# A change to a kernel

A Trainium2 kernel in raw Bass. Each change is traced through the code before it is run; then its result is given, and at the end why.

## The inputs

The reference program's inputs, by name, type and shape:

~~~text
L0_attn_x: float32 [8, 512, 128]
L0_attn_Wq: float32 [128, 128]
L0_attn_bq: float32 [128]
L0_attn_Wdown: float32 [128, 32]
L0_attn_bdown: float32 [32]
L0_attn_Wup: float32 [32, 256]
L0_attn_bup: float32 [256]
L0_attn_Wout: float32 [128, 128]
L0_attn_bout: float32 [128]
L0_ffn_w_gate: int32 [384, 128]
L0_ffn_w_up: int32 [384, 128]
L0_ffn_w_down: int32 [128, 384]
L1_attn_hormone_vectors: float32 [2, 64]
L1_attn_norm_w: float32 [128]
L1_attn_in_proj_w: float32 [128, 512]
L1_attn_conv_w: float32 [256, 4]
L1_attn_conv_b: float32 [256]
L1_attn_x_proj_w: float32 [256, 96]
L1_attn_dt_proj_w: float32 [64, 256]
L1_attn_dt_proj_b: float32 [256]
L1_attn_A_log: float32 [256, 16]
L1_attn_D: float32 [256]
L1_attn_out_proj_w: float32 [256, 128]
L1_ffn_Wg: float32 [128, 8]
L1_ffn_Ws1: float32 [128, 256]
L1_ffn_Ws3: float32 [128, 256]
L1_ffn_Ws2: float32 [256, 128]
L1_ffn_We1: float32 [8, 128, 256]
L1_ffn_We3: float32 [8, 128, 256]
L1_ffn_We2: float32 [8, 256, 128]
~~~

## The kernel

This version passes the check below. Parts that the changes do not touch are left out, as marked.

~~~python
from contextlib import ExitStack
import numpy as np
import concourse.bass as bass
from concourse import mybir
F32 = mybir.dt.float32
BF16 = mybir.dt.bfloat16
I32 = mybir.dt.int32
U32 = mybir.dt.uint32
ALU = mybir.AluOpType
ACT = mybir.ActivationFunctionType
AX = mybir.AxisListType
B, T, D = 8, 512, 128
TT = T // 128
HALF = TT // 2
H, DH = 16, 8
# ... lines 16 to 36 left out
    def __init__(self, sem, per, by=1):
        self.sem, self.per, self.by = sem, per, by
        self.start = 2 * per * by
    def at(self, b, n=None):
        n = self.per if n is None else n
        return (b + 1) * (self.per * self.by) + n * self.by
def constants():
# ... lines 44 to 48 left out
    scale = 1.0 / np.sqrt(DH)
    q_dim = np.arange(128) % 32 // 4
    rope = np.ascontiguousarray(np.stack([cos[q_dim] * scale, sin[q_dim] * scale, cos, sin], 1)).astype(np.float32)
# ... lines 52 to 88 left out
def program(nc, io, out):
    with ExitStack() as ctx:
        def sem(name):
            return ctx.enter_context(nc.semaphore(name))
        def sb(name, shape, dt=F32):
            return ctx.enter_context(nc.sbuf_tensor(name, shape, dt))
# ... lines 95 to 112 left out
        moe = dict(
# ... lines 114 to 117 left out
            xr=internal("moe_xr", (B, 128, TT, D)), xt=internal("moe_xt", (B, 128, T)), ht=internal("moe_ht", (B, 128, T)))
# ... lines 119 to 124 left out
        begin = dict(begun=sem("begun"), negated=sem("negated"), tapped=sem("tapped"))
        w = dict(win=win, wx=wx, wdt=wdt, wo1=wo1, conv_b=conv_b, dt_b=dt_b, d_skip=d_skip, a_log=a_log, gather=gather, shared=shared_w)
        banks = {n: ctx.enter_context(nc.psum_tensor(n, shape, F32)) for n, shape in
                 (("p_s_du", [128, 2, T]), ("p_k_misc", [128, T]), ("p_acc_o", [128, T]), ("p_a_gu", [128, 2, T]),
                  ("p_eb_y_acc", [128, 2, T]))}
        with ExitStack() as left, ExitStack() as right:
            zero = layer0(nc, ctx, left, right, io, moe, ident, norm_w[:, 0:1], w_loaded, layer1_loads, hold, first, w, banks, begin)
        with ExitStack() as left, ExitStack() as right:
            one = layer1(nc, ctx, left, right, io, moe, out, ident, w_loaded, len(layer1_loads), hold, first, w, banks, begin,
# ... lines 134 to 165 left out
def layer0(nc, outer, left, right, io, moe, ident, norm_w, w_loaded, layer1_loads, hold, first, w, banks, begin):
    def sb(name, shape, dt=F32):
        return left.enter_context(nc.sbuf_tensor(name, shape, dt))
    def early(name, shape, dt=F32):
        return right.enter_context(nc.sbuf_tensor(name, shape, dt, side="right"))
    def count(name, per, by=1):
        return Count(outer.enter_context(nc.semaphore(name)), per, by)
    NX, NT, NV, NP = 4, 3, 3, 8
# ... lines 174 to 218 left out
    wg = sb("wg", [128, FF0])
    wu = sb("wu", [128, FF0])
# ... lines 221 to 225 left out
    xt = sb("xt", [128, NT, T])
# ... lines 227 to 241 left out
    hid = sb("hid", [128, FT0, T])
# ... lines 243 to 254 left out
    p_s, p_k, p_acc, p_a, p_eb = (banks[n] for n in ("p_s_du", "p_k_misc", "p_acc_o", "p_a_gu", "p_eb_y_acc"))
    p_a0, p_a1 = p_a[:, 0], p_a[:, 1]
    spread, a_neg, wtap, ht = (first[n] for n in ("spread", "a_neg", "wtap", "ht"))
    loaded0 = outer.enter_context(nc.semaphore("loaded0"))
    setup = outer.enter_context(nc.semaphore("setup"))
    small_loads = [(ident[:], "c_ident"), (wq[:], "wq"), (wdown[:], "wdown"), (wup[:], "wup"), (wout[:], "wout"),
                   (bq[:], "bq"), (bdown[:], "bdown"), (rope[:], "c_rope"),
                   (sum_d[:], "c_sum_d"), (sum_g[:], "c_sum_g"), (sum_e[:], "c_sum_e"),
                   (wg_i, "wg"), (wu_i, "wu"), (wd_i, "wd"), (over_d_f, "c_over_d"), (spread_f, "c_spread"),
                   (not_below_f, "c_not_below"), (route_c[:], "c_route"), (wgate[:], "wgate"), (norm_w, "norm_w")]
    SETUP = 6
# ... lines 266 to 291 left out
    exp_done = count("exp_done", 1)
# ... lines 293 to 303 left out
    gate_full = count("gate_full0", FT0)
    gated = count("gated0", FT0)
    up_full = count("up_full0", FT0)
    hidden_done = count("hidden_done0", FT0)
# ... lines 308 to 336 left out
    def sync(sp):
# ... lines 338 to 346 left out
        def repeat_q(b):
# ... lines 348 to 355 left out
            if b == 1:
                sp.wait_ge(setup, SETUP)
# ... lines 358 to 373 left out
        def store_pre(b):
            for ready, out_sem, to, tile in ((xr_done, xr_out, moe["xr"], xr), (xt2_copied, xt2_out, moe["xt"], xt2),
# ... lines 376 to 431 left out
    def gpsimd(pool):
# ... lines 433 to 441 left out
        def root(b):
            pool.wait_ge(ln_var.sem, ln_var.at(b))
            pool.wait_ge(ln_done.sem, ln_done.at(b - 1))
            nc.gpsimd.tensor_tensor(rstd[:], ve[:], half[:, 0:TT], ALU.pow).then_inc(ln_rstd.sem, 1)
# ... lines 446 to 459 left out
        def second_root(b):
            pool.wait_ge(pre_stats.sem, pre_stats.at(b))
            nc.gpsimd.tensor_tensor(root2[:], var2[:], half[:].rearrange("p (i t) -> p i t", i=2), ALU.pow).then_inc(pre_root.sem, 1)
        def residual(b):
            pool.wait_ge(pre_done.sem, pre_done.at(b, 1))
            pool.wait_ge(xr_out.sem, xr_out.at(b - 1))
            nc.gpsimd.tensor_tensor(xr[:], x1[:, b % 2], rows[:, TT * (b - 1):TT * b, 0:D], ALU.add).then_inc(xr_done.sem, 1)
        def send(kk, tiles):
            if kk == 0 and tiles[0] == 0:
                pool.wait_ge(route.sem, route.at(1))
                hold(pool)
                pool.wait_ge(zeroed, 16 * 2 * CLEARS)
                hold(pool)
            if kk == 1 and tiles[0] == 0:
                pool.wait_ge(sent[0], 16 * GT)
                nc.gpsimd.tensor_copy(rows[:, 0:GT, D], second[:, 0]).then_inc(second_set.sem, 1)
                pool.wait_ge(second_set.sem, second_set.at(1))
                hold(pool)
            for t in tiles:
                nc.gpsimd.indirect_dma_start(moe["rows"][0], bass.IndirectOffsetOnAxis(ap=position[:, 0, kk, t:t + 1], axis=0),
                                             rows[:, t], None).then_inc(sent[kk], 16)
        def main(layer1):
            begin_sets()
            pool.wait_ge(made, MADE)
# ... lines 484 to 504 stand in the diff
            second_root(B - 1)
            layer1["steps"](1, 0, 1)
            residual(B - 1)
            send(1, range(GT))
        def tail(k):
            if k == 1:
                second_root(B)
            if k == 4:
                residual(B)
        return main, tail
    def scalar(act):
        start(act, [ln_done, pre_done, xt_copied, lat_copied, v_copied, sc_copied, exp_done, part1, part2, gated, xt2_copied, ht2_copied, eg_done])
        def normalize(b):
            act.wait_ge(ln_shift.sem, ln_shift.at(b))
            act.wait_ge(xt_full.sem, xt_full.at(b - 1))
            for t in range(TT):
                ins = nc.scalar.activation(xn[:, t], x[:, -b % NX, t], ACT.Identity, bias=below[:, t:t + 1], scale=rstd[:, t:t + 1])
            ins.then_inc(ln_done.sem, 1)
        def pre_normalize(b):
            act.wait_ge(pre_shift.sem, pre_shift.at(b, 2))
            for t in range(TT):
                ins = nc.scalar.activation(rows[:, TT * (b - 1) + t, 0:D], x1[:, b % 2, t], ACT.Identity, bias=below2[:, 0, t:t + 1],
                                           scale=root2[:, 0, t:t + 1])
# ... lines 528 to 530 left out
            for t in range(TT):
                ins = nc.scalar.activation(xnr[:, t], x1[:, b % 2, t], ACT.Identity, bias=below2[:, 1, t:t + 1], scale=rr[:, t:t + 1])
            ins.then_inc(pre_done.sem, 1)
        def copy_xt(b):
            act.wait_ge(xt_full.sem, xt_full.at(b))
            nc.scalar.activation(xt[:, b % NT], p_a0[:], ACT.Copy).then_inc(xt_copied.sem, 1)
        def copy_latent(b):
            act.wait_ge(lat_full.sem, lat_full.at(b))
            nc.scalar.activation(lat[0:LAT], p_a0[0:LAT], ACT.Identity, bias=bdown[:, 0:1]).then_inc(lat_copied.sem, 1)
        def copy_v(b):
            act.wait_ge(v_full.sem, v_full.at(b))
            if b > NV:
                act.wait_ge(weighed.sem, weighed.at(b - NV))
            nc.scalar.activation(v[:, b % NV], p_a0[:], ACT.Copy).then_inc(v_copied.sem, 1)
        def copy_scores(b, j):
            act.wait_ge(scored.sem, scored.at(b, 2 * j + 2))
            act.wait_ge(part3.sem, part3.at(b - 1))
            nc.scalar.activation(sc[:, j], p_s[:, j], ACT.Copy).then_inc(sc_copied.sem, 1)
        def exponentials(b):
            act.wait_ge(shifted.sem, shifted.at(b))
            act.wait_ge(den_full.sem, den_full.at(b - 1))
            act.wait_ge(rest1.sem, rest1.at(b - 1))
            nc.scalar.activation(ex[:], p_s[:], ACT.Exp).then_inc(exp_done.sem, 1)
        def first_part(b):
            act.wait_ge(exp_done.sem, exp_done.at(b))
            act.wait_ge(stacked.sem, stacked.at(b - 1))
            nc.scalar.activation(ex_part[:, 0], ex[:], ACT.Copy).then_inc(part1.sem, 1)
        def second_part(b):
            act.wait_ge(rest1.sem, rest1.at(b))
            nc.scalar.activation(ex_part[:, 1], ex_rest[:], ACT.Copy).then_inc(part2.sem, 1)
        def gate(b, f):
# ... lines 562 to 568 stand in the diff
            nc.scalar.activation(xt2[:], p_acc[:], ACT.Copy).then_inc(xt2_copied.sem, 1)
        def copy_ht2(b):
            act.wait_ge(pre_full.sem, pre_full.at(b, 2))
            act.wait_ge(ht2_out.sem, ht2_out.at(b - 1))
            nc.scalar.activation(ht2[:], p_acc[:], ACT.Copy, scale=norm_w).then_inc(ht2_copied.sem, 1)
        def exp_gates(b):
            act.wait_ge(pre_full.sem, pre_full.at(b, 3))
            i = TT * (b - 1)
            nc.scalar.activation(eg[:, i:i + TT], p_acc[:, 0:TT * E].rearrange("p (t e) -> p t e", e=E), ACT.Exp, scale=-1.0)\
                .then_inc(eg_done.sem, 1)
        def main(layer1):
            normalize(1)
            act.wait_ge(loaded0, 16 * n_small)
            act.wait_ge(made, MADE)
            copy_xt(1)
            copy_latent(1)
            copy_v(1)
            normalize(2)
            copy_xt(2)
            copy_latent(2)
            for b in range(1, B + 2):
                new, old, pre, last, after = b <= B, 1 < b, b > 2, b == B, b == B + 1
                if last:
# ... lines 592 to 597 stand in the diff
                    pre_normalize(b - 2)
                    copy_xt2(b - 2)
                if new:
                    copy_scores(b, 0)
                if pre:
                    copy_ht2(b - 2)
                    exp_gates(b - 2)
                if new:
                    copy_scores(b, 1)
                if last:
                    layer1["gated"](1, 0)
                    layer1["gated"](1, 1)
                if after:
                    layer1["first_part"](1, 0)
                    layer1["first_part"](1, 1)
                    layer1["second_part"](1, 0)
                    layer1["second_part"](1, 1)
                    layer1["convolved"](2, 1)
                if b < B:
                    copy_v(b + 1)
                if new:
                    exponentials(b)
                    first_part(b)
                if last:
                    layer1["copy_xd"](1)
                if b == 3:
# ... lines 624 to 642 stand in the diff
                    layer1["exp_z"](1)
                    layer1["one_more"](1)
                    layer1["log_in"](1)
                if b + 2 <= B:
                    normalize(b + 2)
                    copy_xt(b + 2)
                    copy_latent(b + 2)
        def tail(k):
            if k == 2:
                pre_normalize(B)
            if k == 4:
                copy_xt2(B)
            if k == 5:
                copy_ht2(B)
            if k == 6:
                exp_gates(B)
        return main, tail
    def vector(dve):
        start(dve, [ln_stats, ln_var, ln_shift, turned, products, maxed, lessened, rden_done, weighed, attn_done, hidden_done, x1_done, pre_stats, pre_shift,
                    route])
        def statistics(b):
            i = (b - 1) % NX
            dve.wait_ge(x_in[i].sem, x_in[i].at((b - 1) // NX + 1))
            for t in range(TT):
                ins = nc.vector.bn_stats(stats[:, t], x[:, -b % NX, t])
            ins.then_inc(ln_stats.sem, 1)
            dve.wait_ge(ln_stats.sem, ln_stats.at(b, 1))
            hold(dve)
            for t in range(TT):
                ins = nc.vector.bn_aggr(mv[:, t], stats[:, t])
            ins.then_inc(ln_stats.sem, 1)
            dve.wait_ge(ln_stats.sem, ln_stats.at(b, 2))
            nc.vector.tensor_scalar(ve[:], mv[:, :, 1], EPS, None, ALU.add).then_inc(ln_var.sem, 1)
        def shift_mean(b):
            dve.wait_ge(ln_rstd.sem, ln_rstd.at(b))
            dve.wait_ge(ln_done.sem, ln_done.at(b - 1))
            nc.vector.scalar_tensor_tensor(below[:], mv[:, :, 0], -1.0, rstd[:], ALU.mult, ALU.mult).then_inc(ln_shift.sem, 1)
        def rope_q(b):
            dve.wait_ge(q_full.sem, q_full.at(b, 1))
            dve.wait_ge(turned.sem, turned.at(b - 1))
            nc.vector.scalar_tensor_tensor(turn[:], p_a0[:], bq[:, 0:1], rope[:, 0], ALU.add, ALU.mult).then_inc(turned.sem, 1)
            dve.wait_ge(q_full.sem, q_full.at(b, 2))
            nc.vector.scalar_tensor_tensor(p_a1[:], p_a1[:], bq[:, 1:2], rope[:, 1], ALU.add, ALU.mult).then_inc(turned.sem, 1)
            dve.wait_ge(turned.sem, turned.at(b, 2))
            dve.wait_ge(rq_out.sem, rq_out.at(b - 1))
            nc.vector.tensor_tensor(rq[:], turn[:], p_a1[:], ALU.add).then_inc(turned.sem, 1)
        def rope_k(b):
            dve.wait_ge(q_full.sem, q_full.at(b, 3))
            dve.wait_ge(turned.sem, turned.at(b, 3))
            nc.vector.tensor_tensor(turn[:], p_a0[:], rope[:, 2], ALU.mult).then_inc(turned.sem, 1)
            dve.wait_ge(q_full.sem, q_full.at(b, 4))
            nc.vector.tensor_tensor(p_a1[:], p_a1[:], rope[:, 3], ALU.mult).then_inc(turned.sem, 1)
            dve.wait_ge(turned.sem, turned.at(b, 5))
            dve.wait_ge(products.sem, products.at(b - 1))
            nc.vector.tensor_tensor(p_k[:], turn[:], p_a1[:], ALU.add).then_inc(turned.sem, 1)
# ... lines 698 to 702 left out
            nc.vector.tensor_tensor(score_prod[:, i % 2], qb[:, i], p_k[:].unsqueeze(1).to_broadcast([128, 4, T]), ALU.mult)\
                .then_inc(products.sem, 1)
        def scores_of(j):
            return (p_a0 if j else p_a1)[:].rearrange("p (t h g) -> p t h g", t=TT, g=H)
        def maximum(b, j):
            dve.wait_ge(sc_turned.sem, sc_turned.at(b, j + 1))
            dve.wait_ge(lessened.sem, lessened.at(b - 1, j + 1))
            nc.vector.tensor_reduce(negmax[:, j], scores_of(j), AX.X, ALU.max, negate=True).then_inc(maxed.sem, 1)
        def less_maximum(b, j):
            dve.wait_ge(maxed.sem, maxed.at(b, j + 1))
            nc.vector.tensor_tensor(sc[:, j].rearrange("p (t h g) -> p t h g", t=TT, g=H), scores_of(j),
                                    negmax[:, j].unsqueeze(3).to_broadcast([128, TT, H // 2, H]), ALU.add)\
                .then_inc(lessened.sem, 1)
        def value_products(b, n):
            if n == 0:
                dve.wait_ge(v_copied.sem, v_copied.at(b))
            dve.wait_ge(eb_full.sem, eb_full.at(b, n + 1))
            if n % 4 == 0:
                e = n // 4
                dve.wait_ge(valued.sem, valued.at(b, e - 1) if e >= 2 else valued.at(b - 1, e + 3))
            nc.vector.tensor_tensor(value_prod[:, n % NP], p_eb[:, n % 2], v[:, b % NV], ALU.mult).then_inc(weighed.sem, 1)
# ... lines 724 to 730 stand in the diff
            dve.wait_ge(rden_done.sem, rden_done.at(b))
            dve.wait_ge(acc_full.sem, acc_full.at(b - 1))
            nc.vector.tensor_tensor(attn[:], p_acc[:], rden[:], ALU.mult).then_inc(attn_done.sem, 1)
        def denominators(b):
            dve.wait_ge(attn_done.sem, attn_done.at(b - 1))
            hold(dve)
            dve.wait_ge(den_full.sem, den_full.at(b))
            hold(dve)
            nc.vector.reciprocal(rden[:], p_a1[:]).then_inc(rden_done.sem, 1)
        def add_up(b):
            dve.wait_ge(acc_full.sem, acc_full.at(b))
            dve.wait_ge(biased.sem, biased.at(b))
            dve.wait_ge(xr_done.sem, xr_done.at(b - 2))
            dve.wait_ge(pre_done.sem, pre_done.at(b - 2))
            nc.vector.tensor_tensor(x1[:, b % 2], p_acc[:].rearrange("p (t d) -> p t d", t=TT), x[:, -b % NX], ALU.add)\
                .then_inc(x1_done.sem, 1)
        def pre_statistics(b):
            dve.wait_ge(x1_done.sem, x1_done.at(b))
            dve.wait_ge(pre_root.sem, pre_root.at(b - 1))
            for t in range(TT):
                ins = nc.vector.bn_stats(stats[:, t], x1[:, b % 2, t])
# ... lines 752 to 839 left out
                after(28 + 2 * i)
            nc.vector.tensor_tensor(passed[:], tile_end[:].unsqueeze(1).to_broadcast([128, NTILE, E]),
                                    tile_ramp.unsqueeze(2).to_broadcast([128, NTILE, E]), ALU.is_le).then_inc(route.sem, 1)
            after(31)
            with nc.allow_low_precision("counts up to 8 are exact"):
                nc.vector.tensor_reduce(tile_expert[:, grp], passed[:], AX.X, ALU.add).then_inc(route.sem, 1)
        def main(layer1):
            statistics(1)
            shift_mean(1)
            statistics(2)
            dve.wait_ge(loaded0, 16 * n_small)
            nc.vector.tensor_copy(wg[:], wg_i).then_inc(setup, 1)
            nc.vector.tensor_copy(wu[:], wu_i).then_inc(setup, 1)
            nc.vector.tensor_copy(wd[:].rearrange("p f d -> p (f d)"), wd_i).then_inc(setup, 1)
            nc.vector.tensor_copy(over_d[:].rearrange("p i c -> p (i c)"), over_d_f).then_inc(setup, 1)
            nc.vector.tensor_copy(not_below[:], not_below_f).then_inc(setup, 1)
            nc.vector.tensor_copy(spread[:].rearrange("r i c -> r (i c)"), spread_f).then_inc(setup, 1)
            rope_q(1)
            rope_k(1)
            shift_mean(2)
            for b in range(1, B + 2):
# ... lines 861 to 870 stand in the diff
                    layer1["second_rest"](1, 0)
                if b == 5:
                    dve.wait_ge(w_loaded, 16 * (len(layer1_loads) + 1))
                    dve.wait_ge(begin["begun"], 1)
                    nc.vector.tensor_scalar(a_neg[:], a_neg[:], -1.0, None, ALU.mult).then_inc(begin["negated"], 1)
                    nc.vector.tensor_tensor(wtap[:], wtap[:], w["win"][:, 0:DI].unsqueeze(1).to_broadcast([128, CONV, DI]), ALU.mult)\
                        .then_inc(begin["tapped"], 1)
                if b < B:
                    rope_q(b + 1)
                if new:
                    score_products(b, 2)
                    score_products(b, 3)
                if b < B:
                    rope_k(b + 1)
                if b == B:
                    place(0)
                if old:
                    for n in range(4):
                        value_products(b - 1, n)
                if after:
                    layer1["second_rest"](1, 1)
                    layer1["third_part"](1, 0)
                if new:
                    maximum(b, 0)
# ... lines 895 to 914 stand in the diff
                    choose(0)
                if b == B:
                    layer1["softplus_cut"](1)
                    layer1["softplus_end"](1)
        def tail(k):
            if k == 0:
                pre_statistics(B)
            if k == 2:
                pre_means(B)
            if k == 8:
                choose(1)
            if k == 11:
                place(1)
        return main, tail
    def tensor(pe):
        start(pe, [xt_full, lat_full, q_full, v_full, scored, sc_turned, shifted, den_full, eb_full, valued,
                   gate_full, up_full, acc_full, pre_full, ranked])
        def turn_x(b):
            pe.wait_ge(ln_done.sem, ln_done.at(b))
            if b > 2:
                pe.wait_ge(hidden_done.sem, hidden_done.at(b - 3))
                pe.wait_ge(lessened.sem, lessened.at(b - 2))
            elif b == 2:
                pe.wait_ge(v_copied.sem, v_copied.at(1))
            for t in range(TT):
                ins = nc.tensor.transpose(p_a0[:, bass.ts(t, 128)], xn[:, t], ident[:])
            ins.then_inc(xt_full.sem, 1)
        def latent(b):
            pe.wait_ge(xt_copied.sem, xt_copied.at(b))
            nc.tensor.matmul(p_a0[0:LAT], wdown[:], xt[:, b % NT], start=True, stop=True).then_inc(lat_full.sem, 1)
        def project_q(b):
            pe.wait_ge(lat_copied.sem, lat_copied.at(b))
            nc.tensor.matmul(p_a0[:], wq[:, 0], xt[:, b % NT], start=True, stop=True).then_inc(q_full.sem, 1)
            pe.wait_ge(rden_done.sem, rden_done.at(b - 2))
            nc.tensor.matmul(p_a1[:], wq[:, 1], xt[:, b % NT], start=True, stop=True).then_inc(q_full.sem, 1)
        def project_k(b):
            pe.wait_ge(turned.sem, turned.at(b, 1))
            nc.tensor.matmul(p_a0[:], wup[:, 0], lat[:], start=True, stop=True).then_inc(q_full.sem, 1)
            pe.wait_ge(turned.sem, turned.at(b, 3))
            nc.tensor.matmul(p_a1[:], wup[:, 1], lat[:], start=True, stop=True).then_inc(q_full.sem, 1)
        def project_v(b):
            pe.wait_ge(turned.sem, turned.at(b, 4))
            nc.tensor.matmul(p_a0[:], wup[:, 2], lat[:], start=True, stop=True).then_inc(v_full.sem, 1)
        def sum_scores(b, i):
# ... lines 959 to 964 stand in the diff
            for c in range(4):
                ins = nc.tensor.matmul(p_s[32 * c:32 * c + 32, j], sum_d[:, e], score_prod[:, e, c], start=(e == 0), stop=(e == 1))
            ins.then_inc(scored.sem, 1)
        def turn_scores(b, j):
            pe.wait_ge(sc_copied.sem, sc_copied.at(b, j + 1))
            if j == 0:
                pe.wait_ge(turned.sem, turned.at(min(b + 1, B)))
            else:
                pe.wait_ge(v_copied.sem, v_copied.at(min(b + 1, B)))
                if b == B:
                    pe.wait_ge(hidden_done.sem, hidden_done.at(b - 2))
            for t in range(TT):
                ins = nc.tensor.transpose((p_a0 if j else p_a1)[:, bass.ts(t, 128)], sc[:, j, bass.ts(t, 128)], ident[:])
            ins.then_inc(sc_turned.sem, 1)
        def shift(b, j):
            pe.wait_ge(lessened.sem, lessened.at(b, j + 1))
            for t in range(TT):
                ins = nc.tensor.transpose(p_s[:, j, bass.ts(t, 128)], sc[:, j, bass.ts(t, 128)], ident[:])
            ins.then_inc(shifted.sem, 1)
        def sum_exp(b):
            pe.wait_ge(exp_done.sem, exp_done.at(b))
            if b > 1:
                pe.wait_ge(gated.sem, gated.at(b - 1))
            for j in range(2):
                ins = nc.tensor.matmul(p_a1[64 * j:64 * j + 64], sum_e[:], ex[:, j], start=True, stop=True)
            ins.then_inc(den_full.sem, 1)
        def spread_exp(b, n):
            e, c, j, pair, hh = head(n)
            if n == 0:
                pe.wait_ge(stacked.sem, stacked.at(b))
                if b == 1:
                    pe.wait_ge(setup, SETUP)
            pe.wait_ge(weighed.sem, weighed.at(b, n - 1) if n >= 2 else weighed.at(b - 1, H - 1 + n))
            nc.tensor.matmul(p_eb[:, n % 2], over_d[:, hh], stack[:, j, pair], start=True, stop=True).then_inc(eb_full.sem, 1)
        def sum_values(b, e):
            pe.wait_ge(weighed.sem, weighed.at(b, 4 * e + 4))
            if e == 0:
                pe.wait_ge(x1_done.sem, x1_done.at(b - 1))
                if b > 1:
                    pe.wait_ge(eg_done.sem, eg_done.at(b - 1))
                if b == B - 1:
                    pe.wait_ge(route.sem, route.at(1, 26))
            for c in range(4):
                ins = nc.tensor.matmul(p_acc[32 * c:32 * c + 32], sum_g[:, e], value_prod[:, (4 * e + c) % NP],
# ... lines 1009 to 1029 stand in the diff
            for t in range(TT):
                nc.tensor.matmul(p_acc[:, bass.ts(t, D)], attn[:, bass.ts(t, 128)], wout[:], start=(t == 0), stop=False)
                for f in range(FT0):
                    ins = nc.tensor.matmul(p_acc[:, bass.ts(t, D)], hid[:, f, bass.ts(t, 128)], wd[:, f],
                                           start=False, stop=(t == TT - 1 and f == FT0 - 1))
            ins.then_inc(acc_full.sem, 1)
        def pre_turn(b, i):
            pe.wait_ge(pre_done.sem, pre_done.at(b, i + 1))
            if i:
                pe.wait_ge(xt2_copied.sem, xt2_copied.at(b))
            else:
                pe.wait_ge(x1_done.sem, x1_done.at(b))
                pe.wait_ge(eg_done.sem, eg_done.at(b - 1))
            for t in range(TT):
                ins = nc.tensor.transpose(p_acc[:, bass.ts(t, 128)], xnr[:, t] if i else rows[:, TT * (b - 1) + t, 0:D], ident[:])
            ins.then_inc(pre_full.sem, 1)
        def gate_logits(b):
            pe.wait_ge(ht2_copied.sem, ht2_copied.at(b))
            for t in range(TT):
                ins = nc.tensor.matmul(p_acc[:, bass.ts(t, E)], xt2[:, bass.ts(t, 128)], wgate[:], start=True, stop=True)
            ins.then_inc(pre_full.sem, 1)
        def ranks(grp):
            pe.wait_ge(route.sem, route.at(grp + 1, 15))
            pe.wait_ge(eg_done.sem, eg_done.at(B - 2 if grp == 0 else B))
            for t in range(GT):
                nc.tensor.matmul(p_acc[:, t * E:GT * E], ones[:], mask[:, t].unsqueeze(1).to_broadcast([128, GT - t, E]),
                                 start=(t == 0), stop=False)
            nc.tensor.matmul(p_acc[:, 0:GT * E], not_below[:], mask[:].rearrange("p t e -> p (t e)"), start=False, stop=True)
            nc.tensor.matmul(p_acc[:, GT * E:GT * E + E], ones[:], mask_sum[:], start=True, stop=True).then_inc(ranked.sem, 1)
        def main(layer1):
            pe.wait_ge(loaded0, 16 * n_small)
            pe.wait_ge(made, MADE)
            turn_x(1)
            latent(1)
            project_q(1)
            project_k(1)
            project_v(1)
            turn_x(2)
            latent(2)
            for b in range(1, B + 2):
# ... lines 1070 to 1080 stand in the diff
                    layer1["project_u"](2, 0, (2, 3))
                if new:
                    sum_scores(b, 1)
                if pre:
                    pre_turn(b - 2, 0)
                if b < B:
                    project_k(b + 1)
                if pre:
                    pre_turn(b - 2, 1)
                if new:
                    sum_scores(b, 2)
                if pre:
                    gate_logits(b - 2)
                if b == B:
                    ranks(0)
                if b < B:
                    project_v(b + 1)
                if new:
                    sum_scores(b, 3)
                if last:
                    layer1["project_z"](1, 0)
                if old:
                    spread_exp(b - 1, 2)
                    spread_exp(b - 1, 3)
                if last:
                    layer1["project_z"](1, 1)
                if after:
                    layer1["project_u"](2, 1, (0, 1))
                if new:
                    turn_scores(b, 0)
                    turn_scores(b, 1)
                if old:
                    spread_exp(b - 1, 4)
                    spread_exp(b - 1, 5)
                    sum_values(b - 1, 0)
                if new:
                    shift(b, 0)
                if old:
                    spread_exp(b - 1, 6)
                    spread_exp(b - 1, 7)
                if new:
                    shift(b, 1)
                if last:
                    layer1["x_proj"](1, 0)
# ... lines 1125 to 1148 stand in the diff
                        layer1["project_z"](2, 1)
                    spread_exp(b - 1, 14)
                    spread_exp(b - 1, 15)
                if new:
# ... lines 1153 to 1161 stand in the diff
                    pe.wait_ge(begin["tapped"], 1)
                    pe.wait_ge(exp_done.sem, exp_done.at(b))
                    layer1["project_u"](1, 0, range(CONV))
                    layer1["project_u"](1, 1, range(CONV))
        def tail(k):
            if k == 3:
                pre_turn(B, 0)
            if k == 4:
                pre_turn(B, 1)
            if k == 5:
                gate_logits(B)
            if k == 9:
                ranks(1)
        return main, tail
    done = dict(x1=x1_done, scored=scored, route=route, sent=sent, xr_out=xr_out, xt2_out=xt2_out, ht2_out=ht2_out)
    return dict(sync=sync, gpsimd=gpsimd, scalar=scalar, vector=vector, tensor=tensor, done=done)
def layer1(nc, outer, left, right, io, moe, out, ident, w_loaded, n_loads, hold, first, w, banks, begin, before):
    def sb(name, shape, dt=F32):
        return left.enter_context(nc.sbuf_tensor(name, shape, dt))
    def early(name, shape, dt=F32):
        return right.enter_context(nc.sbuf_tensor(name, shape, dt, side="right"))
# ... lines 1183 to 1186 left out
    NX = 3
# ... lines 1188 to 1194 left out
    xt = early("y_xt", [128, 2, T])
# ... lines 1196 to 1230 left out
    begin["u_taken"] = prep_free
# ... lines 1232 to 1275 left out
    def decay_of(b, k):
        j, h, n = order[k][1], order[k][3], 4 * (b - 1) + k // 8
        if h:
            return steps_of[n % 3][:, bass.ts(j, T)]
        if b == 1:
            return hs[:, k % NA]
        return first_half[n >= QS][:, bass.ts(j, T)]
# ... lines 1283 to 1319 left out
    def sync(sp):
# ... lines 1321 to 1325 left out
        def load_xt(b):
# ... lines 1327 to 1329 left out
            sp.dma_start(xt[:, b % 2], moe["xt"][b - 1]).then_inc(xt_in[b % 2].sem, 16)
# ... lines 1331 to 1342 left out
        def load_weights(j, t):
# ... lines 1344 to 1352 left out
            sp.dma_start(wm[:, r], io["wmoe"][bass.ds(expert, 1)].rearrange("o p c -> p (o c)")).then_inc(wm_in[r].sem, 16)
# ... lines 1354 to 1436 left out
        def batch(b, p, old, new, nxt, tail):
# ... lines 1438 to 1488 left out
    def gpsimd(pool):
# ... lines 1490 to 1512 left out
        def send(kk, t):
# ... lines 1514 to 1521 left out
            nc.gpsimd.indirect_dma_start(moe["rows"][1], bass.IndirectOffsetOnAxis(ap=position[:, 1, kk, t:t + 1], axis=0),
                                         slots[:, GT + t], None).then_inc(sent[kk], 16)
        def fetch(b, kk, t):
# ... lines 1525 to 1535 left out
            nc.gpsimd.indirect_dma_start(xr[:, b - 1, t], None, moe["sums"][grp],
                                         bass.IndirectOffsetOnAxis(ap=position[:, grp, kk, TT * i + t:TT * i + t + 1], axis=0),
                                         compute_op=ALU.add).then_inc(brought[b - 1], 16)
        def batch(b, p, old, new, nxt, tail):
            q = 1 - p
            for k in range(GROUPS):
# ... lines 1542 to 1546 left out
                if old and k == 0 and b <= B:
# ... lines 1548 to 1550 left out
                if old and k == 5 and b <= B:
# ... lines 1552 to 1564 left out
    def scalar(act):
# ... lines 1566 to 1572 left out
        def gated(b, s):
            act.wait_ge(z_done.sem, z_done.at(b - 1))
            copy_out(b, Z0 + s, zr[:, s])
        def silu_u(b, p):
            act.wait_ge(prep_free.sem, prep_free.at(b, U1))
            act.wait_ge(y1_done.sem, y1_done.at(b - 2))
            for s in range(ST):
                nc.scalar.activation(u[p][:, s], ur[:, s], ACT.Silu).then_inc(u_done.sem, 1)
        def silu_z(b, p):
            act.wait_ge(prep_free.sem, prep_free.at(b, Z1))
            act.wait_ge(y_done.sem, y_done.at(b - 2))
            nc.scalar.activation(sz[p][:], zr[:], ACT.Silu).then_inc(z_done.sem, 1)
# ... lines 1585 to 1593 left out
        def exp_z(b):
# ... lines 1595 to 1597 left out
            nc.scalar.activation(ez, az, ACT.Exp, scale=-1.0).then_inc(sp_exp.sem, 1)
# ... lines 1599 to 1612 left out
        def decay(b, k):
# ... lines 1614 to 1616 left out
            if b == 1 and k == 0:
                act.wait_ge(begin["negated"], 1)
# ... lines 1619 to 1631 left out
            nc.scalar.activation(decay_of(b, k), steps_of[n % 3][:, bass.ts(j, T)], ACT.Exp, scale=a_neg[:, g:g + 1]).then_inc(da_done.sem, 1)
# ... lines 1633 to 1638 left out
        def gate(v, j):
            nc.scalar.activation(warm[:], w["conv_b"][:, 0:1], ACT.Silu)
            act.wait_ge(g_full.sem, g_full.at(v))
            act.wait_ge(down_done.sem, down_done.at(v - 1))
            n = size(j)
            nc.scalar.activation(sg[:, 0:n], p_gu[:, 0:n], ACT.Silu).then_inc(g_read.sem, 1)
        def weigh(v, j):
            act.wait_ge(down_done.sem, down_done.at(v))
            act.wait_ge(os_out[j % NO].sem, os_out[j % NO].at(j // NO))
            for i in range(2 * size(j)):
                ins = nc.scalar.activation(os[:, j % NO, i], p_o[:, bass.ts(i, 128)], ACT.Copy, scale=xg[:, j % NX, i, D:D + 1])
            ins.then_inc(os_done.sem, 1)
        def batch(b, p, old, new, nxt, tail):
            q = 1 - p
            for k in range(GROUPS):
# ... lines 1654 to 1665 left out
                for _, j, v in due(b, k, 1):
                    gate(v, j)
# ... lines 1668 to 1670 left out
                if b + 2 <= B:
                    if k in (18, 24):
                        convolved(b + 2, (k - 18) // 6)
                    if k in (27, 30):
                        gated(b + 2, (k - 27) // 3)
# ... lines 1676 to 1695 left out
        return dict(convolved=convolved, gated=gated, silu_u=silu_u, silu_z=silu_z, copy_xd=copy_xd, dt_in=dt_in, exp_z=exp_z,
                    one_more=one_more, log_in=log_in, first_part=first_part, second_part=second_part), main
    def vector(dve):
# ... lines 1699 to 1755 left out
        def batch(b, p, old, new, nxt, tail):
            q = 1 - p
            for k in range(GROUPS):
# ... lines 1759 to 1767 left out
                if old and k == 4:
# ... lines 1769 to 1771 left out
                if old and k == (11 if b == B else 9):
# ... lines 1773 to 1788 left out
    def tensor(pe):
# ... lines 1790 to 1792 left out
        def project_u(b, n, taps):
# ... lines 1794 to 1799 left out
            for k in taps:
                ins = nc.tensor.matmul(bank(b, U0 + n)[:, :], wtap[:, k, bass.ts(n, 128)], ht[:, b % 2, k:k + T], start=(k == 0), stop=(k == CONV - 1))
            if taps[-1] == CONV - 1:
                ins.then_inc(prep_full.sem, 1)
        def project_z(b, n):
# ... lines 1805 to 1808 left out
            nc.tensor.matmul(p_misc[:], w["win"][:, bass.ts(ST + n, 128)], ht[:, b % 2, CONV - 1:], start=True, stop=True)\
# ... lines 1810 to 1816 left out
        def dt_proj(b, s):
            free(b, XD + s)
            nc.tensor.matmul(p_misc[:], w["wdt"][:, bass.ts(s, 128)], xd[0:RDT], start=True, stop=True).then_inc(prep_full.sem, 1)
# ... lines 1820 to 1838 left out
        def turn_pair(j):
# ... lines 1840 to 1847 left out
            for i in range(2 * size(j)):
                ins = nc.tensor.transpose(turned(j)[:, bass.ts(i, 128)], xg[:, j % NX, i, 0:D], ident[:])
            ins.then_inc(xg_turned.sem, 1)
        def gate(v, b, j, t):
            if j is None:
                if t == 0:
                    pe.wait_ge(xt_in[b % 2].sem, xt_in[b % 2].at((b + 1) // 2))
                    pe.wait_ge(half_done.sem, half_done.at(v - 1))
                ins = nc.tensor.matmul(p_gu[:, t], shared[:, bass.ts(t, 128)], xt[:, b % 2], start=True, stop=True)
            elif t < size(j):
                pe.wait_ge(wm_in[(2 * j + t) % NR].sem, wm_in[(2 * j + t) % NR].at(use(j, t)))
                if t == 0:
                    pe.wait_ge(xg_copied.sem, xg_copied.at(j + 1))
                    pe.wait_ge(half_done.sem, half_done.at(v - 1))
                for f in range(FT1):
                    ins = nc.tensor.matmul(p_gu[:, t, bass.ts(f, 256)], wm[:, (2 * j + t) % NR, bass.ts(f, 128)], xgt[:, j % 2, t], start=True, stop=True)
            if t == size(j) - 1:
                ins.then_inc(g_full.sem, 1)
        def up(v, b, j, t):
            if t == 0:
                pe.wait_ge(g_read.sem, g_read.at(v))
            if j is None:
                ins = nc.tensor.matmul(p_gu[:, t], shared[:, FF1 + 128 * t:FF1 + 128 * t + 128], xt[:, b % 2], start=True, stop=True)
            elif t < size(j):
                for f in range(FT1):
                    ins = nc.tensor.matmul(p_gu[:, t, bass.ts(f, 256)], wm[:, (2 * j + t) % NR, FF1 + 128 * f:FF1 + 128 * f + 128], xgt[:, j % 2, t],
# ... lines 1874 to 1876 left out
        def down(v, b, j, t):
            if t == 0:
                pe.wait_ge(half_done.sem, half_done.at(v))
            if j is None:
                if t == 0:
                    pe.wait_ge(res_done.sem, res_done.at(b - 1))
                for i in range(TT):
                    ins = nc.tensor.matmul(p_acc[:, bass.ts(i, D)], sg[:, t, bass.ts(i, 128)],
                                           shared[:, 2 * FF1 + 128 * t:2 * FF1 + 128 * t + 128], start=(t == 0 and i == 0), stop=False)
            elif t < size(j):
# ... lines 1887 to 1889 left out
                for i in range(2):
                    for f in range(FT1):
                        ins = nc.tensor.matmul(p_o[:, bass.ts(2 * t + i, 128)], sg[:, t, 256 * f + 128 * i:256 * f + 128 * i + 128],
# ... lines 1893 to 1895 left out
        def out_proj(b, s):
            pe.wait_ge(y_done.sem, y_done.at(b, s + 1))
            for t in range(TT):
                ins = nc.tensor.matmul(p_acc[:, bass.ts(t, D)], yt[:, s, bass.ts(t, 128)], w["wo1"][:, s], start=False, stop=(s == ST - 1 and t == TT - 1))
            ins.then_inc(acc_full.sem, 1)
        def batch(b, p, old, new, nxt, tail):
            q = 1 - p
            for k in range(GROUPS):
# ... lines 1904 to 1917 left out
                for t in range(2):
                    for c, j, v in due(b, k, t):
                        gate(v, c, j, t)
# ... lines 1921 to 1923 left out
                if old and k == 3:
                    gather_y(b - 1, GROUPS // 4 - 1)
                if old and k == (10 if b == B else 7):
# ... lines 1927 to 1944 left out
def laid_out(i):
# ... lines 1946 to 1962 left out
    return {
# ... lines 1964 to 1971 left out
        "wg": c(a["L0_ffn_w_gate"].T),
        "wu": c(a["L0_ffn_w_up"].T),
# ... lines 1974 to 1995 left out
~~~

## The check

Each version is built for the chip and then run in the instruction-level simulator with its race detector on. The run must end, and the outputs must be finite and agree with the reference within bounds. A version can fail by a data race, a semaphore race, a deadlock, NaN or inf, wrong values, a read of memory that it has not written, or a refusal by the build. The simulator fills memory that was never written with NaN and refuses most reads of bytes that still belong to an earlier tile.

## Change 1, to the kernel above

~~~diff
--- before.py
+++ after.py
@@ -484,21 +484,21 @@
             root(1)
             root(2)
             for b in range(1, B + 1):
-                if 1 <= b - 2:
-                    second_root(b - 2)
                 if b == 1:
                     add_bias(1)
                 if b < B:
                     add_bias(b + 1)
+                if 1 <= b - 2:
+                    second_root(b - 2)
                 if b == B:
                     residual(b - 2)
                     send(0, range(0, 6))
+                if b + 2 <= B:
+                    root(b + 2)
                 first_rest(b)
                 if 1 <= b - 2 and b < B:
                     residual(b - 2)
                 third_part(b)
-                if b + 2 <= B:
-                    root(b + 2)
                 if b == B:
                     send(0, range(6, GT))
             layer1["steps"](1, 0, 0)
@@ -562,7 +562,7 @@
             act.wait_ge(gate_full.sem, gate_full.at(b, f + 1))
             if f == 0:
                 act.wait_ge(acc_full.sem, acc_full.at(b - 1))
-            nc.scalar.activation(hid[:, f], p_a1[:], ACT.Silu, scale=1.0 / 127.0).then_inc(gated.sem, 1)
+            nc.scalar.activation(hid[:, f], p_s[:, 0] if f < 2 else p_a1[:], ACT.Silu, scale=1.0 / 127.0).then_inc(gated.sem, 1)
         def copy_xt2(b):
             act.wait_ge(pre_full.sem, pre_full.at(b, 1))
             act.wait_ge(xt2_out.sem, xt2_out.at(b - 1))
@@ -592,6 +592,9 @@
                     layer1["convolved"](1, 0)
                     layer1["convolved"](1, 1)
                     layer1["silu_u"](1, 0)
+                if old:
+                    gate(b - 1, 0)
+                    gate(b - 1, 1)
                 if after:
                     layer1["convolved"](2, 0)
                 if pre:
@@ -624,19 +627,15 @@
                     act.wait_ge(w_loaded, 16 * (len(layer1_loads) + 1))
                     nc.scalar.activation(a_neg[:], w["a_log"][:], ACT.Exp).then_inc(begin["begun"], 1)
                 if old:
-                    gate(b - 1, 0)
+                    gate(b - 1, 2)
                 if after:
                     layer1["gated"](2, 0)
                 if last:
                     layer1["dt_in"](1, 0)
                 if new:
                     second_part(b)
-                if old:
-                    gate(b - 1, 1)
                 if after:
                     layer1["gated"](2, 1)
-                if old:
-                    gate(b - 1, 2)
                 if last:
                     layer1["dt_in"](1, 1)
                     layer1["silu_z"](1, 0)
@@ -724,7 +723,7 @@
         def hidden(b, f):
             dve.wait_ge(up_full.sem, up_full.at(b, f + 1))
             dve.wait_ge(gated.sem, gated.at(b, f + 1))
-            nc.vector.scalar_tensor_tensor(hid[:, f], p_a0[:], 1.0 / 127.0 ** 2, hid[:, f],
+            nc.vector.scalar_tensor_tensor(hid[:, f], p_s[:, 1] if f < 2 else p_a0[:], 1.0 / 127.0 ** 2, hid[:, f],
                                            ALU.mult, ALU.mult).then_inc(hidden_done.sem, 1)
         def divide(b):
             dve.wait_ge(valued.sem, valued.at(b))
@@ -861,10 +860,14 @@
                 new, old, pre, after = b <= B, 1 < b, b > 2, b == B + 1
                 if new:
                     score_products(b, 0)
+                if old:
+                    hidden(b - 1, 0)
                 if pre:
                     pre_statistics(b - 2)
                 if new:
                     score_products(b, 1)
+                if old:
+                    hidden(b - 1, 1)
                 if pre:
                     pre_means(b - 2)
                 if after:
@@ -895,20 +898,21 @@
                     maximum(b, 1)
                     less_maximum(b, 0)
                     less_maximum(b, 1)
+                if b + 2 <= B:
+                    statistics(b + 2)
                 if old:
                     for n in range(4, H):
                         value_products(b - 1, n)
-                        if n in (8, 11, 14):
-                            hidden(b - 1, (n - 8) // 3)
+                        if n == 9 and b + 2 <= B:
+                            shift_mean(b + 2)
                         if after and n == 7:
                             layer1["third_part"](1, 1)
+                    hidden(b - 1, 2)
                     divide(b - 1)
-                if b + 2 <= B:
-                    statistics(b + 2)
+                elif b + 2 <= B:
+                    shift_mean(b + 2)
                 if new:
                     denominators(b)
-                if b + 2 <= B:
-                    shift_mean(b + 2)
                 if old:
                     add_up(b - 1)
                 if b == B - 1:
@@ -959,6 +963,9 @@
             pe.wait_ge(products.sem, products.at(b, i + 1))
             if i == 0:
                 pe.wait_ge(exp_done.sem, exp_done.at(b - 1))
+                pe.wait_ge(gated.sem, gated.at(b - 1, 2))
+            if i == 2:
+                pe.wait_ge(hidden_done.sem, hidden_done.at(b - 1, 2))
             j, e = divmod(i, 2)
             if b == B and e == 0:
                 pe.wait_ge(begin["u_taken"].sem, begin["u_taken"].at(1, j + 1))
@@ -1009,21 +1016,25 @@
                                        start=(e == 0), stop=(e == 3))
             ins.then_inc(valued.sem, 1)
         def ffn_gate(b, f):
-            if f:
-                pe.wait_ge(gated.sem, gated.at(b, f))
+            if f == 0:
+                pe.wait_ge(exp_done.sem, exp_done.at(b))
+                if b == 1:
+                    pe.wait_ge(setup, SETUP)
+                if b == B - 1:
+                    pe.wait_ge(begin["u_taken"].sem, begin["u_taken"].at(1, 2))
+            elif f == 1:
+                pe.wait_ge(gated.sem, gated.at(b, 1))
             elif b < B:
                 pe.wait_ge(lessened.sem, lessened.at(b + 1, 1))
             else:
                 pe.wait_ge(rden_done.sem, rden_done.at(b))
-            if b == 1 and f == 0:
-                pe.wait_ge(setup, SETUP)
-            nc.tensor.matmul(p_a1[:], wg[:, bass.ts(f, 128)], xt[:, b % NT], start=True, stop=True).then_inc(gate_full.sem, 1)
+            nc.tensor.matmul(p_s[:, 0] if f < 2 else p_a1[:], wg[:, bass.ts(f, 128)], xt[:, b % NT], start=True, stop=True).then_inc(gate_full.sem, 1)
         def ffn_up(b, f):
-            if f:
-                pe.wait_ge(hidden_done.sem, hidden_done.at(b, f))
-            elif b < B:
+            if f == 1:
+                pe.wait_ge(hidden_done.sem, hidden_done.at(b, 1))
+            if f == 2 and b < B:
                 pe.wait_ge(lessened.sem, lessened.at(b + 1))
-            nc.tensor.matmul(p_a0[:], wu[:, bass.ts(f, 128)], xt[:, b % NT], start=True, stop=True).then_inc(up_full.sem, 1)
+            nc.tensor.matmul(p_s[:, 1] if f < 2 else p_a0[:], wu[:, bass.ts(f, 128)], xt[:, b % NT], start=True, stop=True).then_inc(up_full.sem, 1)
         def project_out(b):
             pe.wait_ge(attn_done.sem, attn_done.at(b))
             pe.wait_ge(hidden_done.sem, hidden_done.at(b))
@@ -1070,11 +1081,17 @@
                 new, old, pre, last, after = b <= B, 1 < b, b > 2, b == B, b == B + 1
                 if after:
                     layer1["project_u"](2, 0, (0, 1))
+                if old:
+                    ffn_gate(b - 1, 0)
+                    ffn_up(b - 1, 0)
                 if b < B:
                     project_q(b + 1)
+                if old:
+                    ffn_gate(b - 1, 1)
                 if new:
                     sum_scores(b, 0)
                 if old:
+                    ffn_up(b - 1, 1)
                     spread_exp(b - 1, 0)
                     spread_exp(b - 1, 1)
                 if after:
@@ -1125,24 +1142,20 @@
                 if after:
                     layer1["project_u"](2, 1, (2, 3))
                 if old:
-                    ffn_gate(b - 1, 0)
-                    ffn_up(b - 1, 0)
+                    ffn_gate(b - 1, 2)
                     spread_exp(b - 1, 8)
                     spread_exp(b - 1, 9)
                     sum_values(b - 1, 1)
-                    ffn_gate(b - 1, 1)
+                    ffn_up(b - 1, 2)
                     spread_exp(b - 1, 10)
-                    ffn_up(b - 1, 1)
                     if last:
                         layer1["dt_proj"](1, 0)
                     if after:
                         layer1["project_z"](2, 0)
                     spread_exp(b - 1, 11)
                     spread_exp(b - 1, 12)
-                    ffn_gate(b - 1, 2)
                     spread_exp(b - 1, 13)
                     sum_values(b - 1, 2)
-                    ffn_up(b - 1, 2)
                     if last:
                         layer1["dt_proj"](1, 1)
                     if after:
@@ -1153,9 +1166,11 @@
                     sum_exp(b)
                 if old:
                     sum_values(b - 1, 3)
+                if b + 2 <= B:
+                    turn_x(b + 2)
+                if old:
                     project_out(b - 1)
                 if b + 2 <= B:
-                    turn_x(b + 2)
                     latent(b + 2)
                 if b == B - 1:
                     pe.wait_ge(w_loaded, 16 * (len(layer1_loads) + 1))
~~~

### Trace

1. The hunks, in order.
- Pool main: `add_bias(b + 1)` now precedes `second_root(b - 2)`, and `root(b + 2)` precedes `first_rest(b)` (var2/root2, ve/rstd).
- ACT `gate`: reads `p_s[:, 0]` for f<2, else p_a1.
- ACT main: gates 0 and 1 move to the head of the iteration, and gate 2 stands before `second_part`.
- DVE `hidden`: reads `p_s[:, 1]` for f<2, else p_a0.
- DVE main: hidden 0 and 1 move early and hidden 2 follows the value products. `statistics(b+2)` follows `less_maximum`, and `shift_mean(b+2)` runs at n==9, or directly when b=1.
- PE `sum_scores`: waits on gated and hidden_done are added.
- PE `ffn_gate`/`ffn_up`: new banks and new waits.
- PE main: FFN 0 and 1 are early, FFN 2 keeps a late place, and `turn_x(b+2)` precedes `project_out(b-1)`.

2. Banks. `p_s_du` is [128, 2, 512] fp32, so each index is 2048 bytes, one bank per partition. Does the ACT read of gate 0 collide with the PE write of up 0? They lie in index 0 and index 1, different banks. In `hidden`, the operands are one PSUM tensor and the SBUF tile `hid`. The Trainium skill's PSUM page limits VectorE to one PSUM tensor input, and this respects it.

3. Who last reads p_s before `ffn_gate(b-1, 0)`? Exponentials(b-1) reads both halves. The line `pe.wait_ge(exp_done.sem, exp_done.at(b))`, with argument b-1, covers both. `ffn_up(b-1, 0)` has no wait of its own but follows on PE, so the same wait covers index 1.

4. Iteration B=8: at the end of iteration 7, `project_u(1, 0/1)` writes the bank that `sum_scores` guards with `u_taken.at(1, j+1)`. The call `ffn_gate(7, 0)` meets `if b == B - 1` and waits `u_taken.at(1, 2)`, both halves. ACT reaches `convolved(1,0)`, `convolved(1,1)` ahead of `gate(7,0)`, so that wait is not circular.

5. Second use of each half. `ffn_gate(b-1,1)` waits `gated.at(b-1,1)`, so gate 0 has read index 0. `ffn_up(b-1,1)` waits `hidden_done.at(b-1,1)`, so hidden 0 has read index 1. `sum_scores(b,0)` rewrites index 0 after `gated.at(b-1,2)`. `sum_scores(b,1)` still writes index 0 (divmod(1,2) gives j=0). `sum_scores(b,2)` is the first on index 1 and waits `hidden_done.at(b-1,2)`. Closed.

6. First trip numbers: per=3, start=6. For b=1, `gated.at(0,2)` is 3+2=5 and hidden_done the same, both under the preset 6. For b=2, `gated.at(1,2)` is 8, reached after two gates. The setup wait runs at `ffn_gate(1,0)`, ahead of the first reads of wg and wu.

7. Do FFN 2 accesses to p_a clash? `ffn_gate(b-1,2)` waits `lessened.at(b,1)`: the j=0 scores in p_a1 are consumed. `ffn_up(b-1,2)` waits `lessened.at(b)`: p_a0 is consumed. For argument B, gate 2 waits `rden_done.at(B)`. Up 2 has no wait, but PE already waited lessened(B,2) in `shift(B,1)` and hidden_done(B-1) in `project_out(B-1)`. `sum_exp(b)` waits `gated.at(b-1)`, all three gates, before writing p_a1.

8. `turn_x(b+2)` before `project_out(b-1)`: it writes p_a0 and waits `hidden_done.at(b-1)`, `lessened.at(b)`, `ln_done.at(b+2)`. The last reader, hidden(b-1,2), is covered. `copy_xt(b+2)` overwrites xt slot (b+2)%3, that of b-1; its readers, gate 2 and up 2, are finished once hidden_done(b-1) is full. Can ln_done(b+2) depend on project_out(b-1)? It needs ACT past second_part(b) and ln_shift(b+2), given at n==9. The DVE wait for acc_full(b-1) is in `add_up(b-1)`, later. No cycle.

9. hid reuse: gate(b-1,0) waits acc_full(b-2) when f==0; project_out(b-2) is at the end of PE iteration b-1 and needs nothing from ACT iteration b. Gates 1 and 2 follow on ACT.

10. Head of iteration b=3 as a cycle hunt. PE: gate(2,0), up(2,0), project_q(4), gate(2,1) after ACT gate 0, sum_scores(3,0) after products(3,1), up(2,1) after hidden(2,0). DVE: score_products(3,0), hidden(2,0), pre_statistics(1), score_products(3,1), hidden(2,1), pre_means(1). ACT: gates 0 and 1, then pre_normalize(1), which needs pre_means(1). Every wait points backward, including that of up(2,1).

11. Normalisation, b=1: DVE statistics(3), then through `elif` shift_mean(3), waiting on Pool `root(3)`, which needs ln_var(3) and ln_done(2), both earlier. Middle trip b=4: statistics(6) after less_maximum(4,1), shift_mean(6) at n==9. The buffer mv was last consumed by shift_mean(5), earlier on DVE, and ve by Pool's root(5), whose ln_rstd(5) shift_mean(5) waits for. Last such trip b=6: shift_mean(8); at b=7 neither runs. Each of 3..8 gets exactly one statistics, root and shift_mean.

12. Could `root(b+2)` ahead of `first_rest(b)` lock Pool? It needs statistics(b+2), after less_maximum(b,1), which needs no first_rest(b). It also needs the x load. Where the sync queue issues x(b+2) relative to stores needing third_part(b) is left out; four slots leave room, since slot -(b+2) % 4 was freed by add_up(b-2) in iteration b-1. `add_bias` is also left out; ln_done(b+1) exists by that point.

13. After-iteration b=9: `project_u(2,0,(0,1))` opens a group in `bank(2, U0)` before `ffn_gate(8,0)` starts p_s[:, 0]. If that bank were p_s, the group would be destroyed. The definition of `bank` is left out. The printed lines show the p_s guard only for batch 1, while project_z and dt_proj use p_misc, so no printed line puts batch 2 in p_s. Later p_du writers on PE follow project_out(8), which waits hidden_done(8).

14. Weighing: no printed access is unordered and no printed cycle exists. The riskiest new access is the gate/up write into p_s around scores; the waits on exp_done, u_taken and gated/hidden_done in `sum_scores` close it. Residual doubt lies in the unseen `bank` and sync load order. The forecast is a pass.

Verdict before the run: it passes the check (chance of passing: 79 in 100).

### Result

The version passed the check. It also gave the right result on a Trainium2 chip.

## Why change 1 passed

A near version deadlocked:

~~~text
DeadlockException: Deadlock detected!
simulate(): machine quiescent with 18 timeline(s) still parked — deadlock:
  Core 0: ACT waits for PE, PE waits for ACT.
  Core 0: ACT is stuck at I-3673 (Activation, kernel.py:1584): y_prep_full (Sem182) is 21 and must be >= 22. PE I-9067 (Matmult, kernel.py:1816) would add 1, but comes 6 instructions after I-9058, where PE is stuck; 48 more instructions would add to it.
  Core 0: PE is stuck at I-9058 (Matmult, kernel.py:1031): gated0 (Sem150) is 27 and must be >= 28. ACT I-3676 (Activation, kernel.py:565) would add 1, but comes 3 instructions after I-3673, where ACT is stuck; 2 more instructions would add to it.
[cut]
~~~

From that version to this one:

~~~diff
--- before.py
+++ after.py
@@ -593,9 +593,9 @@
                     layer1["convolved"](1, 1)
                     layer1["silu_u"](1, 0)
-                if after:
-                    layer1["convolved"](2, 0)
                 if old:
                     gate(b - 1, 0)
                     gate(b - 1, 1)
+                if after:
+                    layer1["convolved"](2, 0)
                 if pre:
                     pre_normalize(b - 2)
~~~

The easiest place to break was the last trip, b = 9, on ACT. There PE runs `layer1["project_u"](2, 0, (0, 1))`, `ffn_gate(8, 0)`, `ffn_up(8, 0)` and `ffn_gate(8, 1)`, and only later `layer1["project_u"](2, 0, (2, 3))`. The increment that `convolved(2, 0)` needs sits behind `if taps[-1] == CONV - 1`, so the (2, 3) half gives it.

`ffn_gate(8, 1)` waits `gated.at(b, 1)`. With three increments per batch that is (8 + 1) * 3 + 1 = 28, which ACT's `gate(8, 0)` supplies. This version puts `gate(b - 1, 0)` and `gate(b - 1, 1)` ahead of `layer1["convolved"](2, 0)`. ACT therefore reaches 28 before it blocks on batch 2.

The near version swaps them. ACT parks with `y_prep_full` at 21, needing 22, and PE parks with `gated0` at 27, needing 28. Each missing increment lies behind the other's parked instruction. The message gives the pair and both counts; that its PE adder is the (2, 3) half and the ACT wait is that of `convolved(2, 0)` is likely, as the body of `convolved` is left out.

The deciding rule comes from the code and the message: an in-order engine must not wait on another engine's increment that is queued behind a wait on its own later one.

The trace in hindsight. The forecast was right, and steps 3 to 7 close the real risks of the `p_s` reuse: exp_done, `u_taken`, gated and hidden_done. The decisive order for b = 9 was never tested, however. Step 10 hunts a cycle only at b = 3, and step 13 asks only which bank `project_u(2, 0, (0, 1))` uses, not where ACT's `convolved(2, 0)` stands against the gates. Step 14's "no printed cycle exists" is true but lacked that check.

The recounts hold: 5 and 8 in step 6, and trips 1 to 6 in step 11. Steps 12 and 13 rested on left-out lines, among them the x load order and `bank`; the pass settles both for the simulator, and the correct chip result shows no harm there.

To carry over. When work moves to the head of a software-pipelined loop, walk the drain trip on both engines and check that each in-order queue issues the increment its partner needs before its own wait on that partner's later work.
